# A change to a kernel

A Trainium2 kernel in raw Bass. Each change is traced through the code before it is run; then its result is given, and at the end why.

## The inputs

From the reference program:

~~~python
kernel_name = 'mk_hybrid_d2_jaxref_r8_2926e0'
~~~

The reference program's inputs, by name, type and shape:

~~~text
L0_attn_a_x: float32 [1, 2048, 128]
L0_attn_a_w_qkv: float32 [384, 128]
L0_attn_a_w_out: float32 [128, 128]
L0_attn_a_q_norm_w: float32 [8]
L0_attn_a_k_norm_w: float32 [8]
L0_attn_b_W_qk: float32 [128, 256]
L0_attn_b_b_qk: float32 [256]
L0_attn_b_W_v: float32 [128, 256]
L0_attn_b_b_v: float32 [256]
L0_attn_b_W_g: float32 [128, 256]
L0_attn_b_b_g: float32 [256]
L0_attn_b_W_o: float32 [256, 128]
L0_attn_b_b_o: float32 [128]
L0_ffn_Win: float32 [128, 64]
L0_ffn_bin_: float32 [64]
L0_ffn_W1: float32 [64, 16]
L0_ffn_b1: float32 [64, 16]
L0_ffn_W2: float32 [64, 16]
L0_ffn_b2: float32 [64]
L0_ffn_Wout: float32 [64, 128]
L0_ffn_bout: float32 [128]
L1_attn_a_W_qkv: float32 [384, 128]
L1_attn_a_W_out: float32 [128, 128]
L1_attn_b_time_decay: float32 [128]
L1_attn_b_time_first: float32 [128]
L1_attn_b_time_mix_k: float32 [1, 1, 128]
L1_attn_b_time_mix_v: float32 [1, 1, 128]
L1_attn_b_time_mix_r: float32 [1, 1, 128]
L1_attn_b_Wk: float32 [128, 128]
L1_attn_b_Wv: float32 [128, 128]
L1_attn_b_Wr: float32 [128, 128]
L1_attn_b_Wo: float32 [128, 128]
L1_ffn_ln1_w: float32 [128]
L1_ffn_ln1_b: float32 [128]
L1_ffn_ln2_w: float32 [128]
L1_ffn_ln2_b: float32 [128]
L1_ffn_conv_w: float32 [128, 1, 3]
L1_ffn_attn_w: float32 [128, 384]
L1_ffn_proj_w: float32 [128, 128]
L1_ffn_router_w: float32 [128, 4]
L1_ffn_expert_wv: float32 [4, 128, 1024]
L1_ffn_expert_proj: float32 [4, 512, 128]
~~~

## The kernel

This version passes the check below. Parts that the changes do not touch are left out, as marked.

~~~python
import numpy as np
import concourse.bass as bass
from concourse import mybir
from contextlib import ExitStack
F32 = mybir.dt.float32
BF16 = mybir.dt.bfloat16
ACT = mybir.ActivationFunctionType
ALU = mybir.AluOpType
AX = mybir.AxisListType
T, C, H = 2048, 128, 16
P = 128
NT = T // P
D = C // H
BANK = 512
QC = BANK // P
NQ = T // BANK
NEG = -1e30
PARTS = 3
KROWS = PARTS * PARTS * D
SHIFT = 2
VD = 16
HG = 4
NG = H // HG
GBUFS = 2
# ... lines 25 to 28 left out
        self.sem, self.sent = sem, 0
    def at(self, n):
        return n + self.sent if self.sent else n
    def done(self, n):
        self.sent += n
class Kernel:
    def __init__(self, nc, ctx):
        self.nc, self.ctx, self.counters, self.count = nc, ctx, {}, 0
    def counter(self, name):
        if name not in self.counters:
            self.counters[name] = Counter(self.ctx.enter_context(self.nc.semaphore(name)))
        return self.counters[name]
    def sb(self, name, shape, dtype=F32, ctx=None):
        self.count += 1
        return (ctx or self.ctx).enter_context(self.nc.sbuf_tensor(f"{name}_{self.count}", shape, dtype))
    def ps(self, name, shape, ctx, dtype=F32):
        self.count += 1
        return ctx.enter_context(self.nc.psum_tensor(f"{name}_{self.count}", shape, dtype))
class Chain:
    def __init__(self, eng, counter):
        self.eng, self.counter, self.n = eng, counter, 0
    def __call__(self, ins):
        self.n += 1
        ins.then_inc(self.counter.sem, 1)
        self.eng.wait_ge(self.counter.sem, self.counter.at(self.n))
def bcast(ap, axis, n):
    a = ap.unsqueeze(axis)
    shape = list(a.shape)
    shape[axis] = n
    return a.broadcast_to(shape)
def load_k(eng, tile, k_dram, g, parts, cols, sig):
    rows = k_dram.rearrange("(g h d) a t -> g (d a) h t", h=HG, d=D)
    for a in parts:
        eng.dma_start(tile[a * PARTS * D:(a + 1) * PARTS * D, :, cols], rows[g][:, :, cols]).then_inc(sig.sem, 16)
def load_q(eng, tile, q_dram, g, which, cols, sig):
    rows = q_dram.rearrange("(h d) a t -> h a d t", d=D)
    for h, a in which:
        at = slice(a * PARTS * D, (a + 1) * PARTS * D)
# ... lines 67 to 73 stand in the diff
def parts_stored(k):
    return [k.counter(f"parts_stored{c}") for c in range(NQ)]
def wait_parts(eng, stored):
    for sig in stored:
        eng.wait_ge(sig.sem, sig.at(0))
def load_stage(k, d, w):
    nc = k.nc
    with ExitStack() as ctx:
        maskf = k.sb("mask_f32", [P, P], F32, ctx)
        tp = k.ps("weight_t", [P, BANK], ctx)
        loaded, turned, kept = k.counter("loaded"), k.counter("weights_turned"), k.counter("weights_kept")
# ... lines 85 to 95 left out
        with nc.Block() as block:
            @block.sync
            def _(sp):
                with nc.allow_non_contiguous_dma(reason="per-channel vectors"):
                    for dst, src in plain:
                        sp.dma_start(dst, src).then_inc(loaded.sem, 16)
                sp.wait_ge(loaded.sem, loaded.at(16 * len(plain)))
            @block.tensor
            def _(pe):
                pe.wait_ge(loaded.sem, loaded.at(16 * len(plain)))
                for b in range(QC):
                    ins = nc.tensor.transpose(tp[:, b * P:(b + 1) * P], w["raw"][:, b, :], w["ident"][:])
                ins.then_inc(turned.sem, 1)
            @block.scalar
            def _(act):
                act.wait_ge(turned.sem, turned.at(1))
                nc.scalar.copy(w["wT"][:, 0:QC, :].rearrange("p a b -> p (a b)"), tp[:]).then_inc(kept.sem, 1)
            @block.vector
            def _(dve):
                dve.wait_ge(loaded.sem, loaded.at(16 * len(plain)))
                nc.vector.memset(w["mask_row"][:, 0:BANK - P], 0.0).then_inc(kept.sem, 1)
                nc.vector.tensor_copy(w["mask_row"][:, BANK - P:BANK], maskf[:]).then_inc(kept.sem, 1)
                nc.vector.tensor_copy(w["ident16"][:], w["ident"][:]).then_inc(kept.sem, 1)
# ... lines 119 to 161 left out
    for half in range(2):
        at = slice(half * M0, half * M0 + M0)
# ... lines 164 to 172 left out
def layer_norm(k, src, dst, ident, dst_t=None, affine=None, eps=1e-5):
# ... lines 174 to 179 left out
        shift = k.sb("ln_shift", [P, NT], F32, ctx)
        tp = k.ps("ln_t", [P, NQ, BANK], ctx)
        step, var_ready, std_ready, scale_ready = (k.counter("ln_" + n) for n in ("step", "var", "std", "scale"))
        names = ("dve", "act")
        rows, turned, kept = ([k.counter(f"ln_{what}_{n}") for n in names] for what in ("rows", "turned", "kept"))
        half = NQ // 2
# ... lines 186 to 250 left out
        tp = k.ps("turn", [P, 4, BANK], ctx)
        turned, kept = k.counter("turned"), k.counter("turn_kept")
        units = [(src, dst, q) for src, dst in jobs for q in range(src.shape[1] // QC)]
# ... lines 254 to 269 left out
def output_stage(k, w, pairs, x, turns=()):
    nc = k.nc
    with ExitStack() as ctx:
        src_t = [k.sb(f"turned{n}", [P, T], F32, ctx) for n in range(len(pairs))]
        tp = k.ps("turn", [P, 4, BANK], ctx)
        out = k.ps("project", [P, 4, BANK], ctx)
        turned, kept = k.counter("turned"), k.counter("turn_kept")
        ready, used = k.counter("projected"), k.counter("project_kept")
        NP = len(pairs)
        units = [(pairs[m][0][:, QC * q:QC * q + QC, :], src_t[m][:, q * BANK:(q + 1) * BANK]) for q in range(NQ) for m in range(NP)]
        units += turns
        with nc.Block() as block:
            @block.tensor
            def _(pe):
                def turn(n):
                    if n >= 4:
                        pe.wait_ge(kept.sem, kept.at(n - 3))
                    for i in range(QC):
                        ins = nc.tensor.transpose(tp[:, n % 4, i * P:(i + 1) * P], units[n][0][:, i, :], w["ident"][:])
                    ins.then_inc(turned.sem, 1)
                def project(q):
                    pe.wait_ge(kept.sem, kept.at((q + 1) * NP))
                    for i in range(QC * q, QC * q + QC):
                        if i >= 4:
                            pe.wait_ge(used.sem, used.at(i - 3))
                        for m in range(NP):
                            ins = nc.tensor.matmul(out[:, i % 4, 0:C], src_t[m][:, i * P:(i + 1) * P], pairs[m][1],
                                                   start=m == 0, stop=m == NP - 1)
                        ins.then_inc(ready.sem, 1)
# ... lines 299 to 312 left out
            def _(dve):
                for i in range(NT):
                    dve.wait_ge(ready.sem, ready.at(i + 1))
# ... lines 316 to 320 left out
def project_stage(k, jobs, add_to=False):
    nc = k.nc
    with ExitStack() as ctx:
        out = k.ps("project", [P, 8, BANK], ctx)
        ready, kept = k.counter("projected"), k.counter("project_kept")
        units = [(job, i) for i in range(NT) for job in jobs]
        with nc.Block() as block:
            @block.tensor
            def _(pe):
                for n, ((chunks, dst, bias), i) in enumerate(units):
# ... lines 331 to 336 left out
                    ins.then_inc(ready.sem, 1)
            @block.vector
            def _(dve):
                for n, ((chunks, dst, bias), i) in enumerate(units):
                    width = chunks[0][1].shape[-1]
                    dve.wait_ge(ready.sem, ready.at(n + 1))
# ... lines 343 to 350 left out
        ready.done(len(units))
        kept.done(len(units))
def qkv_stage(k, w, jobs, qkv, parts_dram, mode, turned_sb, loads=(), rows=None):
    nc = k.nc
    half = D // 2
    BANKS = 4
    units = [(job, i) for i in range(NT) for job in jobs]
# ... lines 358 to 419 stand in the diff
                def project(c):
                    for n in range(NU * c, NU * c + NU):
                        (chunks, _, _), i = units[n]
                        if n >= BANKS:
                            pe.wait_ge(evacuated.sem, evacuated.at(n + 1 - BANKS))
                        width = chunks[0][1].shape[-1]
                        for m, (x_t, wgt) in enumerate(chunks):
                            ins = nc.tensor.matmul(out[n % BANKS][:, 0:width], x_t[:, i * P:(i + 1) * P], wgt,
# ... lines 428 to 585 stand in the diff
def attention_plan():
    steps = [(u, kt) for u, (_, j) in enumerate(UNITS) for kt in range(QC * (j + 1))]
    first = [min(t for t, (v, _) in enumerate(steps) if v == u) for u in range(len(UNITS))]
    last = [max(t for t, (v, _) in enumerate(steps) if v == u) for u in range(len(UNITS))]
    stream, due = [], []
    for u, (_, j) in enumerate(UNITS):
        maxima = [("max", u, (h, s, c)) for s in range(QC) for c in range(j + 1) for h in range(HG)]
# ... lines 593 to 598 left out
    stream.append(("shift", len(UNITS) - 1, None))
    ends = [last[(g + 1) * NQ - 1] for g in range(NG)]
    free = [ends[g - GBUFS] + LOAD_STEPS if g >= GBUFS else -1 for g, _ in UNITS]
    ring, at = [], 0
    for t in range(-1, len(steps)):
        for half in range(2):
            for u in range(len(UNITS)):
# ... lines 606 to 612 stand in the diff
            while at < min(want, len(stream)) and t >= free[stream[at][1]]:
                ring.append((t, half) + stream[at])
                at += 1
    for u in range(len(UNITS)):
        if last[u] + 3 >= len(steps):
            ring.append((len(steps), 1, "out", u, None))
# ... lines 619 to 624 stand in the diff
    NU, NS = len(UNITS), len(STEPS)
    RBANKS, PSLOTS = 3, 6
    ROWS = KROWS + SHIFT
    counts = []
    with ExitStack() as ctx:
        uq, uk = ([first_rows[n], k.sb(f"group_{what}", [P, HG, T], BF16, ctx)] for n, what in enumerate("qk"))
        probs = k.sb("probs", [P, PSLOTS, 2, BANK], F32, ctx)
        v9 = k.sb("v_ones", [P, NT, H, D + 1], F32, ctx)
        mpart = k.sb("max_part", [P, 2, HG * QC, NQ], F32, ctx)
        mx = k.sb("row_max", [P, HG * QC], F32, ctx)
        mxb = k.sb("row_max_parts", [P, 2, SHIFT * HG * QC], BF16, ctx)
        mxt = k.sb("row_max_turned", [SHIFT * HG * QC, 2, P], BF16, ctx)
        ot = k.sb("out_turned", [P, BANK], F32, ctx)
        masked = k.sb("masked_scores", [P, 2, BANK], F32, ctx)
        rden = k.sb("inv_denominator", [P, 2, QC, HG], F32, ctx)
# ... lines 640 to 646 stand in the diff
        padded = [k.counter(f"rows_padded{b}") for b in range(GBUFS)]
        shift_in = [k.counter(f"shift_rows_loaded{n}") for n in range(2)]
        stat_full, stat_used = k.counter("stat_bank_full"), k.counter("stat_bank_used")
        max_step, max_ready = k.counter("max_step"), k.counter("row_max_ready")
        scored, expd, pv_done = k.counter("scores_ready"), k.counter("probs_ready"), k.counter("pv_done")
        out_copied, cut = k.counter("pv_copied_out"), k.counter("probs_masked")
        v_cleared, v_ready, acc_cleared = k.counter("v_cleared"), k.counter("v_ready"), k.counter("acc_cleared")
        NL = NROWS * 16
        NPOOL = 5 * 16
        OWN = [n for n, item in enumerate(RING) if item[2] == "max" and item[4][2] == UNITS[item[3]][1]]
        DIAG = [t for t, (u, kt) in enumerate(STEPS) if kt >= QC * UNITS[u][1]]
        def first_col(t):
            u, kt = STEPS[t]
# ... lines 660 to 665 stand in the diff
                def load_group(g):
                    if g >= GBUFS:
                        sp.wait_ge(scored.sem, scored.at(2 * LAST[(g - GBUFS + 1) * NQ - 1] + 2))
                        sp.dma_start(uq[g % GBUFS][KROWS:ROWS].rearrange("r h t -> r (h t)"), w["pad"][0].partition_broadcast(SHIFT)).then_inc(cleared[g % GBUFS].sem, 16)
# ... lines 670 to 681 stand in the diff
                load_shift(0)
                pad_rows(sp, w, uq[1], uk[1], padded[1])
                load_group(1)
                todo = [(item[0], 1, item[3]) for item in RING if item[2] == "shift" and item[3] > 0]
                todo += [(LAST[(g - GBUFS + 1) * NQ - 1] + 1, 0, g) for g in range(GBUFS, NG)]
                for _, is_shift, what in sorted(todo):
# ... lines 688 to 692 left out
            def _(pool):
                nc.gpsimd.memset(v9[:], 1.0).then_inc(v_cleared.sem, 1)
                wait_parts(pool, stored)
# ... lines 696 to 698 left out
                        pool.wait_ge(expd.sem, expd.at(2 * t + hp + 1))
                        tile = probs[:, (2 * t + hp) % PSLOTS, :, 0:P]
                        nc.gpsimd.affine_select(tile, tile, [[0, 2], [1, P]], ALU.is_ge, 0.0, base=0, channel_multiplier=-1).then_inc(cut.sem, 1)
            @block.scalar
            def _(act):
                wait_parts(act, stored)
# ... lines 705 to 710 stand in the diff
                        at = [n for n, item in enumerate(RING) if item[2] == "out" and item[3] == u - 1][0]
                        act.wait_ge(stat_full.sem, stat_full.at(at + 1))
                    nc.scalar.copy(ot[:], acc[:]).then_inc(out_copied.sem, 1)
                for t in range(NS):
                    for hp in range(2):
                        n = 2 * t + hp
# ... lines 717 to 725 left out
            def _(pe):
                def max_unit(n, u, h, s, c):
# ... lines 728 to 732 left out
                    last = nc.tensor.matmul(out[:, 0:width], uq[b][:, h, at:at + P], uk[b][:, h, c * BANK:c * BANK + width],
                                            start=True, stop=True)
                    last.then_inc(stat_full.sem, 1)
                def shift_unit(n, u):
                    rows = SHIFT * HG * QC
                    nc.tensor.transpose(ring[n % RBANKS][0:rows, 0:P // 2].bitcast(BF16), mxb[:, u % 2, :], w["ident16"][:]).then_inc(stat_full.sem, 1)
                def out_unit(n, u):
                    for i in range(QC):
                        last = nc.tensor.transpose(ring[n % RBANKS][:, i * P:(i + 1) * P], ot[:, i * P:(i + 1) * P], w["ident"][:])
                    last.then_inc(stat_full.sem, 1)
                def fill_ring(t, half):
                    for n, (at, which, kind, u, arg) in enumerate(RING):
                        if (at, which) != (t, half):
# ... lines 746 to 757 stand in the diff
                            elif g == 1:
                                pe.wait_ge(padded[1].sem, padded[1].at(2 * 16))
                        elif kind == "shift":
                            pe.wait_ge(max_ready.sem, max_ready.at(u + 1))
                        elif kind == "out":
                            pe.wait_ge(out_copied.sem, out_copied.at(u + 1))
                        if n >= RBANKS:
                            pe.wait_ge(stat_used.sem, stat_used.at(n + 1 - RBANKS))
# ... lines 766 to 771 left out
                def scores(t, hp):
# ... lines 773 to 775 left out
                    if hp == 0 and t == FIRST[u]:
                        pe.wait_ge(shift_in[u % 2].sem, shift_in[u % 2].at(HG * 16 * (u // 2 + 1)))
                    for i in range(2):
                        h = 2 * hp + i
                        last = nc.tensor.matmul(sc[hp][:, i, 0:BANK - f], uk[b][:, h, kt * P:(kt + 1) * P], uq[b][:, h, j * BANK + f:(j + 1) * BANK],
                                                start=True, stop=True)
                    last.then_inc(scored.sem, 1)
                def pv(t):
# ... lines 784 to 790 left out
                    for h in range(HG):
                        last = nc.tensor.matmul(acc[32 * h:32 * h + D + 1, f:BANK], v9[:, kt, g * HG + h, :], probs[:, (2 * t + h // 2) % PSLOTS, h % 2, 0:BANK - f],
                                                start=kt == 0, stop=kt == QC * j + QC - 1, tile_position=(0, 32 * h))
                    last.then_inc(pv_done.sem, 1)
# ... lines 795 to 814 left out
            def _(dve):
                chain = Chain(dve, max_step)
                nc.vector.memset(acc[:], 0.0).then_inc(acc_cleared.sem, 1)
                def step(ins):
                    chain(ins)
                    dve.wait_ge(max_step.sem, max_step.at(chain.n))
                def max_unit(n, u, h, s, c):
# ... lines 822 to 824 left out
                    if c == j:
                        width = (s + 1) * P
                        at = OWN.index(n)
                        if at >= 2:
                            dve.wait_ge(stat_used.sem, stat_used.at(OWN[at - 2] + 1))
                        nc.vector.tensor_tensor_reduce(masked[:, at % 2, 0:width], ring[n % RBANKS][:, 0:width], w["mask_row"][:, BANK - width:BANK], 1.0, NEG,
                                                       ALU.add, ALU.max, accum_out=into).then_inc(stat_used.sem, 1)
                    else:
                        nc.vector.reduce_max(into, ring[n % RBANKS][:], AX.X).then_inc(stat_used.sem, 1)
                    if (h, s, c) == (HG - 1, QC - 1, j):
                        dve.wait_ge(stat_used.sem, stat_used.at(n + 1))
                        row_max(u)
                def row_max(u):
# ... lines 838 to 842 left out
                    nc.vector.tensor_tensor(low, top, high, ALU.subtract).then_inc(max_ready.sem, 1)
                def shift_unit(n, u):
                    if u >= 2:
                        dve.wait_ge(shift_in[u % 2].sem, shift_in[u % 2].at(HG * 16 * (u // 2)))
                    rows = mxt.shape[0]
                    nc.vector.tensor_copy(mxt[:, u % 2, :], ring[n % RBANKS][0:rows, 0:P // 2].bitcast(BF16)).then_inc(stat_used.sem, 1)
                def out_unit(n, u):
# ... lines 850 to 852 left out
                    dst = y[:, j * QC:(j + 1) * QC, g * HG * D:(g + 1) * HG * D].rearrange("p t (h d) -> p t h d", d=D)
                    nc.vector.tensor_tensor(dst, o[:, :, :, 0:D], bcast(rden[:, u % 2], 3, D), ALU.mult).then_inc(stat_used.sem, 1)
                for n, (_, _, kind, u, arg) in enumerate(RING):
                    dve.wait_ge(stat_full.sem, stat_full.at(n + 1))
                    if kind == "max":
                        max_unit(n, u, *arg)
                    elif kind == "shift":
                        shift_unit(n, u)
# ... lines 861 to 867 stand in the diff
        for b in range(GBUFS):
            loaded[b].done(loads_of(NG - GBUFS + b))
        for b in range(GBUFS):
            cleared[b].done(16 * (NG // GBUFS - 1))
        for sig in shift_in:
            sig.done(HG * 16 * NU // 2)
        stat_full.done(len(RING))
# ... lines 875 to 882 left out
        for sig in (v_cleared, v_ready, acc_cleared):
            sig.done(1)
def spline_ffn_stage(k, w, xn_t, x):
    nc = k.nc
    HALF = T // 2
    with ExitStack() as ctx:
# ... lines 889 to 894 left out
        out_ready, biased, out_used = k.counter("spline_out"), k.counter("spline_biased"), k.counter("spline_out_used")
        with nc.Block() as block:
            @block.tensor
            def _(pe):
# ... lines 899 to 905 left out
                for q in range(NQ):
                    half = q // 2
# ... lines 908 to 914 left out
            def _(act):
                for c in range(2):
                    act.wait_ge(fed.sem, fed.at(c + 1))
                    nc.scalar.activation(s2[:, c * BANK:(c + 1) * BANK], sp_in[:, c, :], ACT.Identity,
                                         bias=w["bin"][:, 0:1]).then_inc(s_ready.sem, 1)
# ... lines 920 to 951 left out
def chunk_stage(k, w, kk, v, q_t, k_t, width, keep, out, inner=True):
# ... lines 953 to 957 left out
    with ExitStack() as ctx:
# ... lines 959 to 975 left out
        NS = 5 if inner else 1
# ... lines 977 to 1143 left out
        clipped, exped, step, v_step = k.counter("elu_clipped"), k.counter("elu_exp"), k.counter("elu_step"), k.counter("v9_step")
        v_act = k.counter("v9_act")
        SHARE = 10
        counts = []
# ... lines 1148 to 1187 left out
        step = k.counter("linear_divide")
        counts = []
# ... lines 1190 to 1199 left out
def retention_heads_stage(k, w, v, parts_dram, part, diag, ret):
# ... lines 1201 to 1205 left out
        at = 0 if i < 5 else LONG
# ... lines 1207 to 1210 left out
    NA, NV = len(ACTU), ND + len(DVEU)
# ... lines 1212 to 1215 left out
        qm, km = (k.sb(f"head_{n}", [P, 2, T], BF16, ctx) for n in "qk")
# ... lines 1217 to 1224 left out
        loaded = [k.counter(f"ret_rows_loaded{n}") for n in range(2)]
# ... lines 1226 to 1230 left out
        stored = parts_stored(k)
        PADDED = slice(64, P)
        NL = 2 * PARTS * 16
# ... lines 1234 to 1305 left out
                        ins = nc.tensor.transpose(o_ps[:, j * P:(j + 1) * P], ot[:, j * P:(j + 1) * P], w["ident"][:])
# ... lines 1307 to 1349 left out
                def copy_out(h):
                    act.wait_ge(o_ready.sem, o_ready.at(h + 1))
                    if not isinstance(h, int) or h > 0:
                        act.wait_ge(o_turned.sem, o_turned.at(h))
                    nc.scalar.copy(ot[:], o_ps[:]).then_inc(o_copied.sem, 1)
# ... lines 1355 to 1420 left out
        sq = k.sb("ret_sq", [P, NT, H * VD], F32, ctx)
        ms = k.sb("ret_ms", [P, NT, H], F32, ctx)
        step, squared, ms_ready, std_ready, gated, biased = (k.counter("ret_" + n) for n in ("step", "squared", "ms", "std", "gated", "biased"))
        counts = []
# ... lines 1425 to 1468 left out
        add = k.sb("new_factor", [P, T], F32, ctx)
# ... lines 1470 to 1472 left out
        ps = k.ps("kvr_ps", [P, 4, BANK], ctx)
        step, mixed, fed, kept, w_ready = (k.counter("rwkv_" + n) for n in ("step", "mixed", "fed", "kept", "w"))
        args, exps = k.counter("rwkv_args"), k.counter("rwkv_exps")
        scaled, max_ready, den_ready, num_ready, add_ready, over = (k.counter("rwkv_" + n) for n in ("scaled", "max", "den", "num", "add", "over"))
        counts = []
# ... lines 1478 to 1495 left out
                chain(nc.vector.scalar_tensor_tensor(wt[:], kk, w["first"][:, 0:1], pmax[:, 0:T], ALU.add, ALU.max))
                dve.wait_ge(kept.sem, kept.at(2 * NQ))
                nc.vector.tensor_tensor(e1, pmax[:, 0:T], wt[:], ALU.subtract).then_inc(args.sem, 1)
                nc.vector.scalar_tensor_tensor(e2, kk, w["first"][:, 0:1], wt[:], ALU.add, ALU.subtract).then_inc(args.sem, 1)
# ... lines 1500 to 1536 left out
                nc.scalar.activation(wneg[:], w["decay"][:], ACT.Exp).then_inc(w_ready.sem, 1)
# ... lines 1538 to 1565 left out
        for sig in (max_ready, den_ready, num_ready, add_ready):
# ... lines 1567 to 1570 left out
    step = k.counter("conv_step")
    counts = []
# ... lines 1573 to 1596 left out
        routed, step, added = k.counter("routed"), k.counter("route_step"), k.counter("moe_added")
        upped, gated, hid_ready, downed, out_used = (k.counter("expert_" + n) for n in ("up", "gate", "hidden", "down", "used"))
        counts = []
# ... lines 1600 to 1691 left out
    stored = k.counter("stored")
# ... lines 1693 to 1699 left out
    return [k.sb(f"first_group_{what}", [P, HG, T], BF16, ctx) for what in "qk"]
def turned_parts(k, ctx):
    return k.sb("parts_t", [P, 2, 2, PARTS, BANK], BF16, ctx)
def softmax_layer(k, w, qkv, wo, parts_dram, rows, x, turns=()):
# ... lines 1704 to 1714 left out
        qkv = k.sb("ret_qkv", [P, NT, BANK], F32, ctx)
# ... lines 1716 to 1765 left out
            qkv = k.sb("qkv", [P, NT, 3 * C], F32, inner)
# ... lines 1767 to 1782 left out
    ctx = ExitStack()
# ... lines 1784 to 1799 left out
        parts_dram = [nc.dram_tensor(f"{n}_parts", (C, PARTS, T), BF16, kind="Internal").ap() for n in "qk"]
# ... lines 1801 to 1804 left out
            qkv = k.sb("qkv", [P, NT, 3 * C], F32, inner)
# ... lines 1806 to 1826 left out
    cos, sin = np.cos(ang), np.sin(ang)
    def tiles(a):
        return np.ascontiguousarray(a.reshape(NT, P, -1).transpose(1, 0, 2)).astype(np.float32)
# ... lines 1830 to 1864 left out
~~~

## The check

Each version is built for the chip and then run in the instruction-level simulator with its race detector on. The run must end, and the outputs must be finite and agree with the reference within bounds. A version can fail by a data race, a semaphore race, a deadlock, NaN or inf, wrong values, a read of memory that it has not written, or a refusal by the build. The simulator fills memory that was never written with NaN and refuses most reads of bytes that still belong to an earlier tile.

## Change 1, to the kernel above

~~~diff
--- before.py
+++ after.py
@@ -67,7 +67,8 @@
         eng.dma_start(tile[at, h, cols], bcast(rows[g * HG + h, a][:, cols], 1, PARTS)).then_inc(sig.sem, 16)
 Q_ROWS = [(h, a) for a in range(PARTS) for h in range(HG)]
 NROWS = PARTS + len(Q_ROWS)
-FIRST_COLS, OTHER_COLS, ALL_COLS = slice(0, BANK), slice(BANK, T), slice(0, T)
+EARLY = 2
+OTHER_COLS, ALL_COLS = slice(EARLY * BANK, T), slice(0, T)
 def pad_rows(eng, w, q_tile, k_tile, sig):
     for n, tile in enumerate((q_tile, k_tile)):
         eng.dma_start(tile[KROWS:P].rearrange("r h t -> r (h t)"), w["pad"][n].partition_broadcast(P - KROWS)).then_inc(sig.sem, 16)
@@ -358,62 +359,29 @@
     NU = len(jobs) * QC
     norm = mode == "norm"
     biased = jobs[0][2] is not None
-    ROWS_AFTER = [slice(0, 3), slice(3, 7), slice(7, 9), slice(9, len(Q_ROWS))]
-    act_copies = (0, 1, 2) if mode == "decay" else (0, 2)
-    with ExitStack() as ctx:
-        parts = k.sb("parts", [P, 2, 2, PARTS, QC, C], BF16, ctx)
-        rest = k.sb("parts_rest", [P, 2, 2, QC, C], F32, ctx)
-        work = k.sb("rope_work", [P, 2, QC, C], F32, ctx)
+    with ExitStack() as ctx:
+        rest = k.sb("parts_rest", [P, 2, 2, BANK], F32, ctx)
+        work = k.sb("rope_work", [P, QC, 2 * C], F32, ctx)
         out = [k.ps(f"project{n}", [P, BANK], ctx) for n in range(BANKS)]
-        tp = [k.ps(f"parts_turn{a}", [P, 2, BANK], ctx, BF16) for a in range(PARTS)]
-        loaded = k.counter("loaded")
+        tp = [k.ps(f"turned_qk{n}", [P, 2, BANK], ctx) for n in range(2)]
+        loaded = k.counter("rest_loaded")
         projected, evacuated = k.counter("qkv_projected"), k.counter("qkv_evacuated")
-        ready = [k.counter(f"qk_ready_{n}") for n in "qk"]
-        rounded = [k.counter(f"part_rounded{a}") for a in range(2)]
-        left = [k.counter(f"part_left_{n}") for n in "qk"]
-        turned = [k.counter(f"part_turned{a}") for a in range(PARTS)]
-        copied = [k.counter(f"part_copied{a}") for a in range(PARTS)]
-        step_v, step_p = k.counter("qk_step_dve"), k.counter("qk_step_pool")
+        ready, turned = k.counter("qk_ready"), k.counter("qk_turned")
+        first_cut, rested, second_cut, last_cut = (k.counter("part_" + n) for n in ("first", "rest", "second", "last"))
+        step = k.counter("qk_step")
         stored = parts_stored(k)
-        begun, padded = k.counter("first_block_loaded"), k.counter("rows_padded0")
-        tables = {n: (w["cos"], w["sin"]) for n in "qk"}
+        begun, padded = [k.counter(f"block{c}_rows_loaded") for c in range(EARLY)], k.counter("rows_padded0")
         if norm:
-            tables = {n: (k.sb(f"cos_{n}", [P, NT, D], F32, ctx), k.sb(f"sin_{n}", [P, NT, D], F32, ctx)) for n in "qk"}
-            sq = k.sb("qk_squared", [P, 2, QC, 2 * C], F32, ctx)
-            ms = k.sb("qk_mean_square", [P, NQ, QC, 2, H], F32, ctx)
-            rms = k.sb("qk_inv_rms", [P, NQ, QC, 2, H], F32, ctx)
-            weighted, squared, ms_ready, rms_ready, inverted = (k.counter("qk_" + n) for n in ("tables", "squared", "ms", "rms", "inverted"))
+            cos, sin = (k.sb(f"{n}_weighted", [P, NT, 2, D], F32, ctx) for n in ("cos", "sin"))
+            sq = k.sb("qk_squared", [P, QC, 2 * C], F32, ctx)
+            ms = k.sb("qk_mean_square", [P, NQ, QC, 2 * H], F32, ctx)
+            rms = k.sb("qk_inv_rms", [P, NQ, QC, 2 * H], F32, ctx)
+            weighted, squared, ms_ready, rms_ready = (k.counter("qk_" + n) for n in ("tables", "squared", "ms", "rms"))
         counts = []
         def tiles(c):
             return slice(QC * c, QC * c + QC)
-        def x_of(s, c):
-            return qkv[:, tiles(c), s * C:(s + 1) * C]
-        def wait_raw(eng, c):
-            eng.wait_ge(evacuated.sem, evacuated.at(NU * c + NU))
-        def rotate(eng, chain, s, c, tmp):
-            cos, sin = (t[:, tiles(c), :] for t in tables["qk"[s]])
-            xs = x_of(s, c).rearrange("p t (h d) -> p t h d", d=D)
-            ws = tmp.rearrange("p t (h d) -> p t h d", d=D)
-            eng.tensor_tensor(ws[:, :, :, 0:half], xs[:, :, :, half:], bcast(sin[:, :, 0:half], 2, H), ALU.mult)
-            chain(eng.tensor_tensor(ws[:, :, :, half:], xs[:, :, :, 0:half], bcast(sin[:, :, half:], 2, H), ALU.mult))
-            chain(eng.tensor_tensor(xs, xs, bcast(cos, 2, H), ALU.mult))
-            return eng.tensor_tensor(x_of(s, c), x_of(s, c), tmp, ALU.add)
-        def make_ready(eng, chain, s, c, tmp):
-            if mode == "decay":
-                xs = x_of(s, c).rearrange("p t (h d) -> p t h d", d=D)
-                table = w["qdecay" if s == 0 else "kdecay"][:, tiles(c), :]
-                last = eng.tensor_tensor(xs, xs, bcast(table, 3, D), ALU.mult)
-            else:
-                if c > 0:
-                    eng.wait_ge(ready[s].sem, ready[s].at(c))
-                last = rotate(eng, chain, s, c, tmp)
-            if norm:
-                chain(last)
-            else:
-                last.then_inc(ready[s].sem, 1)
-        def normalise(eng, s, c):
-            xs = x_of(s, c).rearrange("p t (h d) -> p t h d", d=D)
-            eng.tensor_tensor(xs, xs, bcast(rms[:, c, :, s, :], 3, D), ALU.mult).then_inc(ready[s].sem, 1)
+        def by_group(ap):
+            return ap.rearrange("p t (g d) -> p t g d", d=D)
         with nc.Block() as block:
             @block.tensor
             def _(pe):
@@ -428,158 +396,158 @@
                                                    start=(m == 0), stop=(m == len(chunks) - 1))
                         ins.then_inc(projected.sem, 1)
                 def turn(c):
-                    for a in range(PARTS):
-                        if c > 0:
-                            pe.wait_ge(copied[a].sem, copied[a].at(c))
-                        for s in range(2):
-                            if a < 2:
-                                pe.wait_ge(rounded[a].sem, rounded[a].at(2 * c + s + 1))
-                            else:
-                                pe.wait_ge(left[s].sem, left[s].at(2 * c + 2))
-                            for i in range(QC):
-                                ins = nc.tensor.transpose(tp[a][:, s, i * P:(i + 1) * P], parts[:, c % 2, s, a, i, :], w["ident16"][:])
-                        ins.then_inc(turned[a].sem, 1)
-                for n in range(NQ + 2):
-                    if n < NQ:
-                        project(n)
-                    if n >= 2:
-                        turn(n - 2)
-            def copy_out(eng, copy, a, c):
-                eng.wait_ge(turned[a].sem, turned[a].at(c + 1))
-                if c >= 2:
-                    eng.wait_ge(stored[c - 2].sem, stored[c - 2].at(2 * 16))
-                copy(turned_sb[:, c % 2, :, a, :], tp[a][:]).then_inc(copied[a].sem, 1)
+                    pe.wait_ge(ready.sem, ready.at(c + 1))
+                    if c >= 2:
+                        pe.wait_ge(rested.sem, rested.at(c - 1))
+                    for s in range(2):
+                        for i in range(QC):
+                            ins = nc.tensor.transpose(tp[c % 2][:, s, i * P:(i + 1) * P], qkv[:, QC * c + i, s * C:(s + 1) * C], w["ident"][:])
+                    ins.then_inc(turned.sem, 1)
+                project(0)
+                project(1)
+                for n in range(NQ):
+                    turn(n)
+                    if n + 2 < NQ:
+                        project(n + 2)
             @block.scalar
             def _(act):
-                for n in range(NQ + 2):
-                    c = n - 1
-                    if 0 <= c < NQ:
-                        for s in range(2):
-                            act.wait_ge(ready[s].sem, ready[s].at(c + 1))
-                            if c >= 2:
-                                act.wait_ge(turned[0].sem, turned[0].at(c - 1))
-                            nc.scalar.copy(parts[:, c % 2, s, 0], x_of(s, c)).then_inc(rounded[0].sem, 1)
-                    if n < NQ and not biased:
-                        for u in range(NU * n, NU * n + NU):
-                            (_, dst, _), i = units[u]
-                            act.wait_ge(projected.sem, projected.at(u + 1))
-                            nc.scalar.copy(dst[:, i, :], out[u % BANKS][:, 0:dst.shape[-1]]).then_inc(evacuated.sem, 1)
-                    if n < NQ and norm:
-                        wait_raw(act, n)
-                        if n >= 2:
-                            act.wait_ge(ms_ready.sem, ms_ready.at(n - 1))
-                        nc.scalar.activation(sq[:, n % 2], qkv[:, tiles(n), 0:2 * C], ACT.Square).then_inc(squared.sem, 1)
-                    if 0 <= c < NQ:
-                        for s in range(2):
-                            act.wait_ge(left[s].sem, left[s].at(2 * c + 1))
-                            if c >= 2:
-                                act.wait_ge(turned[1].sem, turned[1].at(c - 1))
-                            nc.scalar.copy(parts[:, c % 2, s, 1], rest[:, c % 2, s]).then_inc(rounded[1].sem, 1)
-                    if n < NQ and norm:
-                        act.wait_ge(ms_ready.sem, ms_ready.at(n + 1))
-                        nc.scalar.sqrt(rms[:, n], ms[:, n]).then_inc(rms_ready.sem, 1)
+                def evacuate(c):
+                    for u in range(NU * c, NU * c + NU):
+                        (_, dst, _), i = units[u]
+                        act.wait_ge(projected.sem, projected.at(u + 1))
+                        nc.scalar.copy(dst[:, i, :], out[u % BANKS][:, 0:dst.shape[-1]]).then_inc(evacuated.sem, 1)
+                def square(c):
+                    act.wait_ge(evacuated.sem, evacuated.at(NU * c + NU))
+                    if c > 0:
+                        act.wait_ge(ms_ready.sem, ms_ready.at(c))
+                    nc.scalar.activation(sq[:], qkv[:, tiles(c), 0:2 * C], ACT.Square).then_inc(squared.sem, 1)
+                def root(c):
+                    act.wait_ge(ms_ready.sem, ms_ready.at(c + 1))
+                    nc.scalar.sqrt(rms[:, c], ms[:, c]).then_inc(rms_ready.sem, 1)
+                if not biased:
+                    evacuate(0)
+                    if norm:
+                        square(0)
+                    evacuate(1)
+                    if norm:
+                        root(0)
+                        square(1)
+                for n in range(NQ):
+                    act.wait_ge(turned.sem, turned.at(n + 1))
                     if n >= 2:
-                        for a in act_copies:
-                            copy_out(act, nc.scalar.copy, a, n - 2)
-            def cut_rest(eng, ops, s, c):
-                if 0 <= c < NQ:
-                    eng.wait_ge(rounded[0].sem, rounded[0].at(2 * c + s + 1))
-                    ops.tensor_tensor(rest[:, c % 2, s], x_of(s, c), parts[:, c % 2, s, 0], ALU.subtract).then_inc(left[s].sem, 1)
-            def cut_last(eng, ops, s, c):
-                if 0 <= c < NQ:
-                    eng.wait_ge(rounded[1].sem, rounded[1].at(2 * c + s + 1))
-                    if c >= 2:
-                        eng.wait_ge(turned[2].sem, turned[2].at(c - 1))
-                    ops.tensor_tensor(parts[:, c % 2, s, 2], rest[:, c % 2, s], parts[:, c % 2, s, 1], ALU.subtract).then_inc(left[s].sem, 1)
+                        act.wait_ge(stored[n - 2].sem, stored[n - 2].at(2 * 16))
+                    nc.scalar.copy(turned_sb[:, n % 2, :, 0, :], tp[n % 2][:]).then_inc(first_cut.sem, 1)
+                    if norm and n + 1 < NQ:
+                        root(n + 1)
+                    if not biased and n + 2 < NQ:
+                        evacuate(n + 2)
+                        if norm:
+                            square(n + 2)
+                    act.wait_ge(rested.sem, rested.at(n + 1))
+                    nc.scalar.copy(turned_sb[:, n % 2, :, 1, :], rest[:, n % 2]).then_inc(second_cut.sem, 1)
             @block.vector
             def _(dve):
-                chain = Chain(dve, step_v)
+                chain = Chain(dve, step)
+                def rotate(c, last):
+                    if c > 0:
+                        dve.wait_ge(ready.sem, ready.at(c))
+                    x = qkv[:, tiles(c), 0:2 * C]
+                    if norm:
+                        xs, ws = (ap.rearrange("p t (s h d) -> p t s h d", s=2, d=D) for ap in (x, work[:]))
+                        wide = [(xs[:, :, s], ws[:, :, s], cos[:, tiles(c), s], sin[:, tiles(c), s], H) for s in range(2)]
+                    else:
+                        wide = [(by_group(x), by_group(work[:]), w["cos"][:, tiles(c)], w["sin"][:, tiles(c)], 2 * H)]
+                    for xs, ws, _, sin_c, n in wide:
+                        nc.vector.tensor_tensor(ws[:, :, :, 0:half], xs[:, :, :, half:], bcast(sin_c[:, :, 0:half], 2, n), ALU.mult)
+                        ins = nc.vector.tensor_tensor(ws[:, :, :, half:], xs[:, :, :, 0:half], bcast(sin_c[:, :, half:], 2, n), ALU.mult)
+                    chain(ins)
+                    for xs, _, cos_c, _, n in wide:
+                        ins = nc.vector.tensor_tensor(xs, xs, bcast(cos_c, 2, n), ALU.mult)
+                    chain(ins)
+                    last()
+                    return nc.vector.tensor_tensor(x, x, work[:], ALU.add)
+                def mean_square(c):
+                    dve.wait_ge(squared.sem, squared.at(c + 1))
+                    chain(nc.vector.tensor_reduce(ms[:, c], by_group(sq[:]), AX.X, ALU.add))
+                    nc.vector.tensor_scalar(ms[:, c], ms[:, c], 1.0 / D, 1e-6, ALU.mult, ALU.add).then_inc(ms_ready.sem, 1)
+                def normalise(c):
+                    dve.wait_ge(rms_ready.sem, rms_ready.at(c + 1))
+                    chain(nc.vector.reciprocal(rms[:, c], rms[:, c]))
+                    x = by_group(qkv[:, tiles(c), 0:2 * C])
+                    nc.vector.tensor_tensor(x, x, bcast(rms[:, c], 3, D), ALU.mult).then_inc(ready.sem, 1)
+                def prepare(c, between):
+                    if biased:
+                        for u in range(NU * c, NU * c + NU):
+                            (_, dst, bias), i = units[u]
+                            dve.wait_ge(projected.sem, projected.at(u + 1))
+                            nc.vector.tensor_tensor(dst[:, i, :], out[u % BANKS][:, 0:dst.shape[-1]], bias, ALU.add).then_inc(evacuated.sem, 1)
+                    if norm:
+                        mean_square(c)
+                    dve.wait_ge(evacuated.sem, evacuated.at(NU * c + NU))
+                    if mode == "decay":
+                        between()
+                        for s, table in enumerate((w["qdecay"], w["kdecay"])):
+                            x = by_group(qkv[:, tiles(c), s * C:(s + 1) * C])
+                            ins = nc.vector.tensor_tensor(x, x, bcast(table[:, tiles(c), :], 3, D), ALU.mult)
+                        ins.then_inc(ready.sem, 1)
+                    elif norm:
+                        chain(rotate(c, between))
+                        normalise(c)
+                    else:
+                        rotate(c, between).then_inc(ready.sem, 1)
+                def cut_rest(c):
+                    dve.wait_ge(first_cut.sem, first_cut.at(c + 1))
+                    nc.vector.tensor_tensor(rest[:, c % 2], tp[c % 2][:], turned_sb[:, c % 2, :, 0, :], ALU.subtract).then_inc(rested.sem, 1)
+                def cut_last(c):
+                    dve.wait_ge(second_cut.sem, second_cut.at(c + 1))
+                    nc.vector.tensor_tensor(turned_sb[:, c % 2, :, 2, :], rest[:, c % 2], turned_sb[:, c % 2, :, 1, :], ALU.subtract).then_inc(last_cut.sem, 1)
                 if norm:
-                    for n in "qk":
-                        for table, src in zip(tables[n], (w["cos"], w["sin"])):
-                            ins = nc.vector.tensor_tensor(table[:], src[:], bcast(w[n + "n"][:], 1, NT), ALU.mult)
+                    for s, n in enumerate("qk"):
+                        for table, src in ((cos, w["cos"]), (sin, w["sin"])):
+                            ins = nc.vector.tensor_tensor(table[:, :, s, :], src[:], bcast(w[n + "n"][:], 1, NT), ALU.mult)
                     ins.then_inc(weighted.sem, 1)
                     dve.wait_ge(weighted.sem, weighted.at(1))
-                for n in range(NQ + 2):
-                    cut_rest(dve, nc.vector, 0, n - 1)
-                    if n < NQ:
-                        if biased:
-                            for u in range(NU * n, NU * n + NU):
-                                (_, dst, bias), i = units[u]
-                                dve.wait_ge(projected.sem, projected.at(u + 1))
-                                nc.vector.tensor_tensor(dst[:, i, :], out[u % BANKS][:, 0:dst.shape[-1]], bias, ALU.add).then_inc(evacuated.sem, 1)
-                        if norm:
-                            dve.wait_ge(squared.sem, squared.at(n + 1))
-                            chain(nc.vector.tensor_reduce(ms[:, n].rearrange("p t s h -> p t (s h)"),
-                                                          sq[:, n % 2].rearrange("p t (g d) -> p t g d", d=D), AX.X, ALU.add))
-                            nc.vector.tensor_scalar(ms[:, n], ms[:, n], 1.0 / D, 1e-6, ALU.mult, ALU.add).then_inc(ms_ready.sem, 1)
-                        wait_raw(dve, n)
-                        make_ready(nc.vector, chain, 0, n, work[:, 0])
-                    cut_last(dve, nc.vector, 0, n - 1)
-                    if n < NQ and norm:
-                        dve.wait_ge(rms_ready.sem, rms_ready.at(n + 1))
-                        nc.vector.reciprocal(rms[:, n], rms[:, n]).then_inc(inverted.sem, 1)
-                        dve.wait_ge(inverted.sem, inverted.at(n + 1))
-                        normalise(nc.vector, 0, n)
-                    if n >= 2:
-                        for a in range(PARTS):
-                            if a not in act_copies:
-                                copy_out(dve, nc.vector.tensor_copy, a, n - 2)
+                prepare(0, lambda: None)
+                for n in range(NQ):
+                    if n + 1 < NQ:
+                        prepare(n + 1, lambda: cut_rest(n))
+                    else:
+                        cut_rest(n)
+                    cut_last(n)
                 counts.append(chain.n)
             @block.gpsimd
             def _(pool):
-                chain = Chain(pool, step_p)
-                if norm:
-                    pool.wait_ge(weighted.sem, weighted.at(1))
-                for n in range(NQ + 1):
-                    cut_rest(pool, nc.gpsimd, 1, n - 1)
-                    if n < NQ:
-                        wait_raw(pool, n)
-                        if norm:
-                            pool.wait_ge(squared.sem, squared.at(n + 1))
-                        make_ready(nc.gpsimd, chain, 1, n, work[:, 1])
-                    cut_last(pool, nc.gpsimd, 1, n - 1)
-                    if n < NQ and norm:
-                        pool.wait_ge(inverted.sem, inverted.at(n + 1))
-                        normalise(nc.gpsimd, 1, n)
-                counts.append(chain.n)
+                with nc.allow_non_contiguous_dma(reason="per-channel vectors"):
+                    for dst, src in loads:
+                        pool.dma_start(dst, src).then_inc(loaded.sem, 16)
+                if rows:
+                    for c in range(EARLY):
+                        pool.wait_ge(stored[c].sem, stored[c].at(2 * 16))
+                        cols = slice(c * BANK, (c + 1) * BANK)
+                        load_k(pool, rows[1], parts_dram[1], 0, range(PARTS), cols, begun[c])
+                        load_q(pool, rows[0], parts_dram[0], 0, Q_ROWS, cols, begun[c])
             @block.sync
             def _(sp):
                 if rows:
                     pad_rows(sp, w, *rows, padded)
-                with nc.allow_non_contiguous_dma(reason="per-channel vectors"):
-                    for dst, src in loads:
-                        sp.dma_start(dst, src).then_inc(loaded.sem, 16)
                 for c in range(NQ):
-                    for a in range(PARTS):
-                        sp.wait_ge(copied[a].sem, copied[a].at(c + 1))
+                    sp.wait_ge(last_cut.sem, last_cut.at(c + 1))
                     cols = slice(c * BANK, (c + 1) * BANK)
                     for s in range(2):
                         sp.dma_start(parts_dram[s][:, :, cols], turned_sb[:, c % 2, s]).then_inc(stored[c].sem, 16)
-                    if rows:
-                        if c == 0:
-                            sp.wait_ge(stored[0].sem, stored[0].at(2 * 16))
-                            load_k(sp, rows[1], parts_dram[1], 0, range(PARTS), FIRST_COLS, begun)
-                        load_q(sp, rows[0], parts_dram[0], 0, Q_ROWS[ROWS_AFTER[c]], FIRST_COLS, begun)
                 if loads:
                     sp.wait_ge(loaded.sem, loaded.at(16 * len(loads)))
         loaded.done(16 * len(loads))
         projected.done(len(units))
         evacuated.done(len(units))
-        for a in range(2):
-            ready[a].done(NQ)
-            rounded[a].done(2 * NQ)
-            left[a].done(2 * NQ)
-        for a in range(PARTS):
-            turned[a].done(NQ)
-            copied[a].done(NQ)
+        for sig in (ready, turned, first_cut, rested, second_cut, last_cut):
+            sig.done(NQ)
         for sig in stored:
             sig.done(2 * 16)
-        step_v.done(counts[0])
-        step_p.done(counts[1])
+        step.done(counts[0])
         if norm:
             weighted.done(1)
-            for sig in (squared, ms_ready, rms_ready, inverted):
+            for sig in (squared, ms_ready, rms_ready):
                 sig.done(NQ)
 UNITS = [(g, j if g % 2 == 0 else NQ - 1 - j) for g in range(NG) for j in range(NQ)]
 LOAD_STEPS = 10
@@ -606,7 +574,7 @@
                 if t == last[u] + 3 and half == 1:
                     ring.append((t, half, "out", u, None))
             if t < 0:
-                want = due[0][0] if half else 0
+                want = due[0][0] + AHEAD if half else 0
             else:
                 room = [(min(n, len(stream)) - at, 2 * (d - t) - half) for n, d in due]
                 want = at + max([0] + [-(-n // max(1, left)) for n, left in room if n > 0])
@@ -619,6 +587,7 @@
     assert at == len(stream)
     return steps, first, last, ring
 LATE = 3
+AHEAD = 8
 def attention_stage(k, w, v, parts_dram, first_rows, scale, y):
     nc = k.nc
     STEPS, FIRST, LAST, RING = attention_plan()
@@ -640,7 +609,7 @@
         ring = [k.ps(f"stat{n}", [P, BANK], ctx) for n in range(RBANKS)]
         sc = [k.ps(f"score{n}", [P, 2, BANK], ctx) for n in range(2)]
         acc = k.ps("pv", [P, BANK], ctx)
-        loaded, begun = [k.counter(f"group_loaded{b}") for b in range(GBUFS)], k.counter("first_block_loaded")
+        loaded, begun = [k.counter(f"group_loaded{b}") for b in range(GBUFS)], [k.counter(f"block{c}_rows_loaded") for c in range(EARLY)]
         cleared = [k.counter(f"shift_rows_cleared{b}") for b in range(GBUFS)]
         by_pool = k.counter("rows_loaded_by_pool")
         stored = parts_stored(k)
@@ -660,6 +629,13 @@
             return max(0, kt - QC * UNITS[u][1]) * P
         def loads_of(g):
             return NL * (g // GBUFS + 1) - (0 if g % GBUFS else NPOOL)
+        def load_shift_rows(eng, u, heads):
+            g, j = UNITS[u]
+            for h in heads:
+                rows = uq[g % GBUFS][KROWS:ROWS, h, j * BANK:(j + 1) * BANK].rearrange("n (i q) -> n i q", q=P)
+                eng.dma_start(rows, mxt[h * SHIFT * QC:(h + 1) * SHIFT * QC, u % 2, :]).then_inc(shift_in[u % 2].sem, 16)
+        def shift_at(u):
+            return [n for n, item in enumerate(RING) if item[2] == "shift" and item[3] == u][0]
         with nc.Block() as block:
             @block.sync
             def _(sp):
@@ -670,12 +646,8 @@
                     load_k(sp, uk[g % GBUFS], parts_dram[1], g, range(PARTS), ALL_COLS, loaded[g % GBUFS])
                     load_q(sp, uq[g % GBUFS], parts_dram[0], g, Q_ROWS, ALL_COLS, loaded[g % GBUFS])
                 def load_shift(u):
-                    at = [n for n, item in enumerate(RING) if item[2] == "shift" and item[3] == u][0]
-                    g, j = UNITS[u]
-                    sp.wait_ge(stat_used.sem, stat_used.at(at + 1))
-                    for h in range(HG):
-                        rows = uq[g % GBUFS][KROWS:ROWS, h, j * BANK:(j + 1) * BANK].rearrange("n (i q) -> n i q", q=P)
-                        sp.dma_start(rows, mxt[h * SHIFT * QC:(h + 1) * SHIFT * QC, u % 2, :]).then_inc(shift_in[u % 2].sem, 16)
+                    sp.wait_ge(stat_used.sem, stat_used.at(shift_at(u) + 1))
+                    load_shift_rows(sp, u, range(HG // 2 if u == 0 else HG))
                 wait_parts(sp, stored)
                 load_k(sp, uk[0], parts_dram[1], 0, range(PARTS), OTHER_COLS, loaded[0])
                 load_q(sp, uq[0], parts_dram[0], 0, Q_ROWS[0:2], OTHER_COLS, loaded[0])
@@ -705,6 +677,8 @@
                 load_q(act, uq[0], parts_dram[0], 0, Q_ROWS[2:7], OTHER_COLS, loaded[0])
                 act.wait_ge(v_cleared.sem, v_cleared.at(1))
                 nc.scalar.copy(v9[:, :, :, 0:D], v[:, :, 2 * C:3 * C].rearrange("p t (h d) -> p t h d", d=D)).then_inc(v_ready.sem, 1)
+                act.wait_ge(stat_used.sem, stat_used.at(shift_at(0) + 1))
+                load_shift_rows(act, 0, range(HG // 2, HG))
                 def copy_out(u):
                     act.wait_ge(pv_done.sem, pv_done.at(LAST[u] + 1))
                     if u >= 1:
@@ -746,12 +720,13 @@
                             continue
                         if kind == "max" and arg == (0, 0, 0):
                             g = UNITS[u][0]
-                            if u == 0:
-                                pe.wait_ge(begun.sem, begun.at(NL))
-                                pe.wait_ge(padded[0].sem, padded[0].at(2 * 16))
+                            if u < EARLY:
+                                pe.wait_ge(begun[u].sem, begun[u].at(NL))
                             else:
                                 pe.wait_ge(loaded[g % GBUFS].sem, loaded[g % GBUFS].at(loads_of(g)))
-                            if u == 1:
+                            if u == 0:
+                                pe.wait_ge(padded[0].sem, padded[0].at(2 * 16))
+                            if u == EARLY:
                                 pe.wait_ge(by_pool.sem, by_pool.at(NPOOL))
                             if g >= GBUFS:
                                 pe.wait_ge(cleared[g % GBUFS].sem, cleared[g % GBUFS].at(16 * (g // GBUFS)))
@@ -861,7 +836,8 @@
                     else:
                         out_unit(n, u)
                 counts.append(chain.n)
-        begun.done(NL)
+        for sig in begun:
+            sig.done(NL)
         by_pool.done(NPOOL)
         for sig in padded:
             sig.done(2 * 16)
~~~

### Trace

1. Hunks in order.
- Constants: `FIRST_COLS` goes, `EARLY = 2`, `OTHER_COLS` becomes columns 1024..2047.
- `qkv_stage`: part buffers, the bf16 `tp` banks and Pool's compute go. New: `rest` [P,2,2,512], `work` [P,4,256], two f32 `tp` pairs, counters `ready`, `turned`, `first_cut`, `rested`, `second_cut`, `last_cut`, `step`. The `loads` and early row loads move to Pool; `begun` becomes two counters.
- Plan: `want = due[0][0] + AHEAD` at t = -1, AHEAD = 8.
- Attention: shift rows of unit 0 are split between SP and ACT; PE's load waits change; `begun` is closed per block.

2. Space. PSUM: `out` takes 4 banks and `tp` 2 x 4096 B = 4 banks, 8 in all. SBUF: `parts` (12288 B) goes, `rest` stays 8192 B, `work` stays 4096 B, `sq` falls from 8192 to 4096 B. It shrinks.

3. Shapes. `by_group(x)` is [P,4,32,8]; `bcast(sin_c[:, :, 0:half], 2, 32)` is [P,4,32,4], against `xs[:, :, :, half:]` [P,4,32,4]. With norm, `xs[:, :, s]` is [P,4,16,8] and `cos[:, tiles(c), s]` is [P,4,8]. `rms[:, c]` [P,4,32] broadcasts to [P,4,32,8]. Each has three free dims at most, and all agree. The PE transpose is fp32 in, fp32 out, through `w["ident"]`, filled in an earlier block. `cut_rest` has one PSUM input and one SBUF input, which the Trainium skill's PSUM page allows VectorE (at most one tensor from PSUM). ACT's copy of `tp` spans two banks; the advanced-details page says one instruction may read several.

4. Can the four engines lock, norm case, NU = 4? PE runs project(0), then project(1), whose unit 4 waits evacuated 1. ACT: evacuate(0), square(0), evacuate(1), root(0) on ms_ready 1. DVE prepare(0): squared 1, reduce, ms_ready 1, rotate, rms_ready 1, ready 1. PE turn(0) gives turned 1, then project(2) on evacuated 5..8, all done.
ACT n=0: first_cut 1, root(1) on ms_ready 2. DVE prepare(1) needs squared 2 (square(1), issued before the loop), gives ms_ready 2, then reaches `last()`, cut_rest(0), on first_cut 1, already given. normalise(1) needs rms_ready 2 from root(1). ACT then does evacuate(2), square(2), waits rested 1, gives second_cut 1; DVE cut_last(0) gives last_cut 1.

5. Middle trip n=2: ACT waits turned 3, which needs ready 3 (prepare(2)) and `rested.at(1)`. Then it waits `stored[0]` at 32; SP stored after last_cut 1, which precedes prepare(2) on DVE. Last trip: n=3 calls cut_rest(3) on first_cut 4; ACT got turned 4 from ready 4 in prepare(3), and stored[1] from last_cut 2, issued before prepare(3). No loop of waits.

6. Biased case. DVE evacuates at the head of prepare(c), before `between()`. With NU = 8, project(1) waits evacuated 9..12, met inside prepare(1) ahead of cut_rest(0). Closed for any NU. Norm together with bias would never call square, so mean_square would hang; the job lists are left out, and no printed line shows that pairing.

7. Does `tp[c % 2]` get rewritten under a reader? turn(2) waits rested 1: DVE's read of `tp[0]` is complete, and that read waited first_cut 1, so ACT's read is complete too. ACT reading `tp[1]` beside PE writing `tp[0]` uses other banks. `out` banks stay guarded by evacuated.

8. Is `rest[:, 0]` overwritten early by cut_rest(2)? It waits first_cut 3; ACT gave that after stored[0], stored after last_cut 1, so both cut_last(0) and the second ACT copy are past. `turned_sb[:, 0]` has the same guard; part 2 follows second_cut, behind the same ACT wait.

9. `work` now has one copy. rotate(c) begins with `dve.wait_ge(ready.sem, ready.at(c))`; ready c comes from the add that read `work`, or from normalise after `chain(rotate(...))`. `chain(ins)` covers only the last of four writes in norm mode; they share one engine, whose queue the Trainium skill calls strict FIFO, and the wait follows the last. The skill warns that DRAIN gives no same-engine read-after-write safety; here the pairs reduce to scale, reciprocal to multiply and cos multiply to add each have a chain wait. The `sq` buffer: square(c) waits ms_ready c, after the reduce of c-1.

10. Late binding: `lambda: cut_rest(n)` runs inside prepare(n + 1) while n is unchanged. `counts[0]` is DVE's chain only; `step.done(counts[0])` matches, and all six per-block counters rise NQ times.

11. Pool's early loads. Each waits `stored[c]` at 32, both full DMAs, before reading those DRAM columns. Per block: 3 + 12 DMAs of 16 = 240 = NL, matching `begun[u].at(NL)` and `sig.done(NL)`. Pad rows are partitions 72..127, loads 0..71: disjoint. SP still waits `loaded` before its block ends.

12. Does unit 1 read columns not yet loaded? Unit (0,1) needs k columns 0..1023 and q columns 512..1023: begun[0] and begun[1], both waited. Unit 2 waits loaded[0] at 240 - 80 = 160: SP's 3 + 2 and ACT's 5 DMAs give 160; by_pool, 80, moves to `u == EARLY`, the first unit needing columns from 1024. Pool's five DMAs are in left-out lines.

13. Shift rows of unit 0. ACT waits `stat_used.at(shift_at(0) + 1)`, after DVE's write of `mxt`, as SP does. Heads 0,1 from SP and 2,3 from ACT: 64 in all, what PE waits for. Unit 2's increments on shift_in[0] come only after DVE's own wait at 64 in shift_unit(2), so no partial mix meets the wait. Can ACT stall the ring here? Ring items up to the shift, plus eight maxima, need PE, DVE and loads; ACT's `load_q` is issued before this wait, and `v_cleared` is Pool's first act. No cycle.

14. AHEAD. Eight more unit-1 maxima read `uq` columns within 512..1023, of all 128 partitions, while unit 0's shift DMA writes columns 0..511: disjoint. Their shift rows there are still pad, since load_shift(1) follows unit 1's own shift item. `free` is -1 for groups 0 and 1, so t = -1 admits them, and later `room` simply counts fewer left.

15. Weighing. No certain fault was found. Residual doubt is in unseen callers (norm with bias, other uses of `FIRST_COLS`). The riskiest new access is PE's rewrite of `tp[c % 2]` in turn(c), closed by `pe.wait_ge(rested.sem, rested.at(c - 1))`. The forecast is a pass.

Verdict before the run: it passes the check (chance of passing: 83 in 100).

### Result

The version passed the check. It also gave the right result on a Trainium2 chip.

## Why change 1 passed

A near version deadlocked:

~~~text
DeadlockException: Deadlock detected!
simulate(): machine quiescent with 56 timeline(s) still parked — deadlock:
  core 0 I-7451: parked on SemWait { wait: SyncWait { sync_type: semaphore, id: 115, ant_name: Some("qkv_evacuated"), wait_mode: sem_ge_imm, wait_value: Some(33), wait_reg: None }, receive_overhead_ns: 29 }
  core 0 I-7515: parked on SemWait { wait: SyncWait { sync_type: semaphore, id: 117, ant_name: Some("qk_turned"), wait_mode: sem_ge_imm, wait_value: Some(5), wait_reg: None }, receive_overhead_ns: 8 }
~~~

From that version to this one:

~~~diff
--- before.py
+++ after.py
@@ -407,7 +407,7 @@
                 project(1)
                 for n in range(NQ):
+                    turn(n)
                     if n + 2 < NQ:
                         project(n + 2)
-                    turn(n)
             @block.scalar
             def _(act):
@@ -450,4 +450,6 @@
                 chain = Chain(dve, step)
                 def rotate(c, last):
+                    if c > 0:
+                        dve.wait_ge(ready.sem, ready.at(c))
                     x = qkv[:, tiles(c), 0:2 * C]
                     if norm:
~~~

The order of the two PE calls keeps this alive: `turn(n)` stands before `project(n + 2)`. ACT evacuates blocks 0 and 1, then waits for `turned` before it reaches `evacuate(n + 2)`. On the biased path DVE evacuates in `prepare`, and reaches `prepare(2)` only after `cut_rest(0)`, which waits on ACT's `first_cut`. So `project(2)` may need evacuations that exist only after `turn(0)`.

The near version issued `project(n + 2)` first. With NU = 8, units 16..23 wait for `evacuated` 13..20, while only 16 arrive before `turn(0)`; unit 20 needs 17. The message fits: I-7451 waits on `qkv_evacuated` at 33, which is 16 carried from an earlier one-job call plus 17. I-7515 waits on `qk_turned` at 5, which is 4 carried plus 1. That NU = 8 is inferred from these values, since the job lists are not printed; the message does not say whether the call was biased.

With the order kept, `turn(0)` needs only `ready` 1, given by `prepare(0)`. ACT then passes to `first_cut` and the rest, and `project(2)` is fed. At NU = 4 the swapped order needs only 5..8, which are present.

The rule, from the code: an in-order engine must not wait for a count whose producer waits on a later instruction of that engine.

The trace in hindsight. Steps 4 to 6 decided the pass. Step 4 walked the right order, but only for "NU = 4", where the swapped order would not hang either, so the property that matters was not isolated; step 15 named the `tp` rewrite as riskiest. Step 6 is false in "project(1) waits evacuated 9..12": at NU = 8 units 8..15 wait 5..12, of which 5..8 come from block 0. Its closing still holds. Step 14 took the eight extra items to be unit-1 maxima, though the lines that fill `due` are left out. The pass settles for the tested calls the doubts about norm with bias and a leftover `FIRST_COLS`.

To carry over. When a software-pipelined loop is reordered, trace the in-order engine's waits at the largest unit count per block, comparing evacuations needed with those the other engines can give before the call now placed later.
